# A change to a kernel

A Trainium2 kernel in raw Bass. Each change is traced through the code before it is run; then its result is given, and at the end why.

## The inputs

From the reference program:

~~~python
kernel_name = 'mk_hybrid_d1_jaxref_r4_16d077'
~~~

The reference program's inputs, by name, type and shape:

~~~text
L0_attn_a_x: float32 [16, 512, 512]
L0_attn_a_Wq: float32 [512, 512]
L0_attn_a_Wk: float32 [512, 512]
L0_attn_a_Wv: float32 [512, 512]
L0_attn_a_Wbeta: float32 [16, 512]
L0_attn_a_Wg1: float32 [32, 512]
L0_attn_a_Wg2: float32 [512, 32]
L0_attn_a_g_norm: float32 [512]
L0_attn_a_Wo: float32 [512, 512]
L0_attn_b_Wq: float32 [512, 512]
L0_attn_b_Wk: float32 [128, 512]
L0_attn_b_Wv: float32 [128, 512]
L0_attn_b_memory: float32 [128, 128]
L0_attn_b_memory_norm: float32 [128, 1]
L0_attn_b_memory_weight: float32 [1]
L0_ffn_W: float32 [512, 512]
L0_ffn_b: float32 [512]
L0_ffn_lora_A: float32 [8, 16, 512]
L0_ffn_lora_B: float32 [8, 512, 16]
L0_ffn_gate_w: float32 [8, 512]
L0_ffn_gate_b: float32 [8]
~~~

## The kernel

This version passes the check below. Parts that the changes do not touch are left out, as marked.

~~~python
from contextlib import ExitStack
import concourse.bass as bass
from concourse import mybir
F32 = mybir.dt.float32
F32R = mybir.dt.float32r
ALU = mybir.AluOpType
ACT = mybir.ActivationFunctionType
AX = mybir.AxisListType
P = 128
KT = 4
D = P * KT
H = 16
HD = D // H
HPT = P // HD
SPAN = 256
TS = SPAN // P
C = 64
NB = 32
LN_EPS = 1e-5
EPS = 1e-6
def split3(pe, out, a_hi, a_lo, b_hi, b_lo, first, last):
    pe.matmul(out, a_hi, b_hi, start=first, stop=False)
    pe.matmul(out, a_hi, b_lo, start=False, stop=False)
    return pe.matmul(out, a_lo, b_hi, start=False, stop=last)
def delta_rule_layer(nc, dims, x_in, w_main, w_gb, w_g2, g_norm, ident_in, masks_in, ones_in, out):
    NBATCH, SEQ = dims
    SPB = SEQ // SPAN
    tri_dram = nc.dram_tensor("tri_dram", [TS * 4, H, NB, NB], F32, kind="Internal").ap()
    beta_dram = nc.dram_tensor("beta_dram", [TS * 4, H, NB], F32, kind="Internal").ap()
    inv_dram = nc.dram_tensor("inv_dram", [TS * 4, H, NB, NB], F32, kind="Internal").ap()
    with ExitStack() as ctx:
        def sb(name, shape, dt=F32):
            return ctx.enter_context(nc.sbuf_tensor(name, shape, dt))
        def sem(name):
            return ctx.enter_context(nc.semaphore(name))
        bank = [ctx.enter_context(nc.psum_tensor(f"span_bank{n}", [P, 512], F32)) for n in range(8)]
        BA, BB, BC, BD = bank[0], bank[1], bank[2], bank[3]
        NW = 4
        w_hi = sb("w_hi", [P, NW, KT, D], F32R)
# ... lines 40 to 46 stand in the diff
        head_ones = sb("head_ones", [P, P])
        eps_t = sb("eps_t", [P, 1])
        minus_half = sb("minus_half", [P, TS])
        ln_eps = sb("ln_eps", [P, TS])
        x_sp = sb("x_sp", [P, TS, D])
        x_res = sb("x_res", [P, TS, D])
# ... lines 53 to 56 left out
        x_hi = sb("x_hi", [P, KT, SPAN], F32R)
        x_lo = sb("x_lo", [P, KT, SPAN], F32R)
        sq = sb("sq", [P, KT, SPAN])
        r_norm = sb("r_norm", [P, KT, SPAN])
# ... lines 61 to 73 stand in the diff
        uw = sb("uw", [P, TS, H, 2 * HD])
        gt = sb("gt", [P, 2, TS, KT, HD])
        state = sb("state", [P, SPB * 4 + 1, KT * HD])
        o_hi = sb("o_hi", [P, KT, SPAN], F32R)
        o_lo = sb("o_lo", [P, KT, SPAN], F32R)
        og_both = sb("og_both", [P, 2, KT, SPAN])
        og, og_sq = og_both[:, 0, :, :], og_both[:, 1, :, :]
        rhs2 = og_both[:, :, :, :].rearrange("p c g i -> p (c g i)").rearrange("p (t h e) -> p t h e", t=TS, h=H)
        w_in = sem("w_in"); w_split = sem("w_split"); c_in = sem("c_in"); pool_consts = sem("pool_consts"); dve_consts = sem("dve_consts")
# ... lines 83 to 89 stand in the diff
        gate_proj = sem("gate_proj"); gate_ready = sem("gate_ready")
        ktok = sem("ktok"); rhs_k_ready = sem("rhs_k_ready")
        kk_ready = sem("kk_ready"); tri_ready = sem("tri_ready")
        tri_out = sem("tri_out"); lane_in = sem("lane_in"); inv_ready = sem("inv_ready")
        inv_out = sem("inv_out"); inv_in = sem("inv_in")
        u0_mm = sem("u0_mm"); u0_ready = sem("u0_ready"); p_mm = sem("p_mm"); rhs2_ready = sem("rhs2_ready")
        u1_mm = sem("u1_mm"); uw_ready = sem("uw_ready")
        mw_mm = sem("mw_mm"); qeff_ready = sem("qeff_ready"); gt_mm = sem("gt_mm"); gt_ready = sem("gt_ready")
        chain_mm = sem("chain_mm"); state_ready = sem("state_ready")
        o_mm = sem("o_mm"); og_ready = sem("og_ready"); sq2_ready = sem("sq2_ready"); ms_ready = sem("ms_ready")
        ro_ready = sem("ro_ready"); ogn_ready = sem("ogn_ready"); ohi_ready = sem("ohi_ready"); olo_ready = sem("olo_ready")
        wo_mm = sem("wo_mm"); x2_ready = sem("x2_ready"); x2_stored = sem("x2_stored")
        dve_own = sem("dve_own"); ln_ready = sem("ln_ready"); ln2_ready = sem("ln2_ready"); pool_own = sem("pool_own")
        x_rows = x_in.rearrange("b (s t p) d -> b s p t d", p=P, t=TS)
        out_rows = out.rearrange("b (s t p) d -> b s p t d", p=P, t=TS)
        def at(b, s, per, k):
            return b * (SPB * per) + (s * per + k)
# ... lines 107 to 120 left out
        def _(sp):
            sp.sem_inc(x2_ready, CREDIT)
            sp.sem_inc(x2_stored, STORE_CREDIT)
            for n in range(NW):
                if n:
                    sp.wait_ge(w_split, 2 * n)
# ... lines 127 to 133 stand in the diff
            sp.dma_start(gnorm_half[:, :], g_norm).then_inc(c_in, 16)
# ... lines 135 to 141 stand in the diff
                        i0 = NB * (pb % 2)
                        sp.dma_start(tri_dram[t * 4 + pb].rearrange("h j i -> j h i"),
                                     tri[NB * pb:NB * pb + NB, s, t, :, :, i0:i0 + NB].rearrange("j g e i -> j (g e) i")
                                     ).then_inc(tri_out, 16)
                sp.wait_ge(beta_out, at(b, s, 16, 16))
                sp.dma_start(lane_b[:, :], beta_dram.rearrange("u h i -> (u h) i")).then_inc(lane_in, 16)
                sp.wait_ge(tri_out, at(b, s, 16 * TS * 4, 16 * TS * 4))
                sp.dma_start(lane_t[:, :, :], tri_dram.rearrange("u h j i -> (u h) j i")).then_inc(lane_in, 16)
            def from_lanes(b, s):
                sp.wait_ge(inv_ready, at(b, s, 1, 1))
                sp.dma_start(inv_dram.rearrange("u h j i -> (u h) j i"), lane_t[:, :, :]).then_inc(inv_out, 16)
                sp.wait_ge(inv_out, at(b, s, 16, 16))
                for t in range(TS):
                    for pb in range(4):
                        sp.dma_start(inv_b[NB * pb:NB * pb + NB, t, :, :],
# ... lines 157 to 163 left out
            def begin(first, second, third):
                to_lanes(*first)
                from_lanes(*first)
                to_lanes(*second)
# ... lines 168 to 180 left out
        def _(pool):
# ... lines 182 to 186 left out
            pool.wait_ge(c_in, 80)
# ... lines 188 to 192 left out
            def output_lo(b, s):
                for t in range(TS):
                    cols = slice(P * t, P * t + P)
                    pool.wait_ge(ohi_ready, at(b, s, TS, t + 1))
                    pool.tensor_tensor(o_lo[:, :, cols], og[:, :, cols], o_hi[:, :, cols].bitcast(F32), ALU.subtract).then_inc(olo_ready, 1)
            def begin(first, second, third):
                inverse_std(*first)
                inverse_std(*second)
# ... lines 201 to 210 left out
        def _(act):
            for n in range(NW):
                act.wait_ge(w_in, 16 * (n + 1))
# ... lines 214 to 219 stand in the diff
                act.dma_start(x_sp[:, :, :], x_rows[b % NBATCH, s]).then_inc(x_loaded, 16)
            def turned(b, s):
                for n in range(2):
                    act.wait_ge(xT_ready, at(b, s, 2, n + 1))
                    act.activation(x_hi[:, 2 * n:2 * n + 2, :], (BA, BD)[n][:, :], ACT.Copy).then_inc(xhi_ready, 1)
            def take_k(b, s, n):
                g = slice(2 * n, 2 * n + 2)
                act.wait_ge(kproj, at(b, s, 2, n + 1))
                act.activation(kq[:, g, 0, :], (BC, BD)[n][:, :].rearrange("p (g i) -> p g i", g=2), ACT.Silu).then_inc(ksilu_ready, 1)
                act.wait_ge(ksilu_ready, at(b, s, 2, n + 1))
# ... lines 230 to 239 stand in the diff
                               ACT.Silu).then_inc(q_ready, 1)
            def take_gate(b, s):
                for n in range(2):
                    act.wait_ge(gate_proj, at(b, s, 2, n + 1))
                    act.activation(gate[:, s, 2 * n:2 * n + 2, :], (BA, BB)[n][:, :], ACT.Tanh, scale=0.5).then_inc(gate_ready, 1)
            def k_inverse_norms(b, s):
# ... lines 246 to 248 left out
                for n in range(2):
                    v = r_norm[:, 2 * n:2 * n + 2, :]
                    act.wait_ge(ln_ready, at(b, s, 2, n + 1))
                    act.activation(v, v, ACT.Exp, scale=-0.5).then_inc(rk_ready, 1)
            def take_v(b, s, t):
                act.wait_ge(vproj, at(b, s, TS, t + 1))
                act.activation(rhs[:, s, t, :, 0:HD], (BA, BB)[t][:, :].rearrange("p (h e) -> p h e", h=H),
                               ACT.Copy).then_inc(v_ready, 1)
            def take_k_rows(b, s):
                for t in range(TS):
                    act.wait_ge(ktok, at(b, s, TS, t + 1))
                    act.activation(rhs[:, s, t, :, HD:2 * HD], (BD, BC)[t][:, :].rearrange("p (h e) -> p h e", h=H),
                                   ACT.Copy).then_inc(rhs_k_ready, 1)
            def take_upper(b, s, q):
                t, n = divmod(q, 2)
                act.wait_ge(u0_mm, at(b, s, 2 * TS, q + 1))
                act.activation(uw[:, t, 8 * n:8 * n + 8, :], bank[4 + q][:, :].rearrange("p (h e) -> p h e", h=8),
                               ACT.Copy).then_inc(u0_ready, 1)
            def take_lower(b, s, q):
                t, n = divmod(q, 2)
                act.wait_ge(u1_mm, at(b, s, 2 * TS, q + 1))
                act.activation(uw[:, t, 8 * n:8 * n + 8, :], bank[4 + q][:, :].rearrange("p (h e) -> p h e", h=8),
                               ACT.Copy).then_inc(uw_ready, 1)
            def take_transition(b, s):
                act.wait_ge(gt_mm, at(b, s, 1, 1))
                for half in range(2):
                    act.activation(gt[:, half, :, :, :].rearrange("p t g e -> p (t g e)"), bank[6 + half][:, 0:SPAN],
                                   ACT.Copy, scale=-1.0).then_inc(gt_ready, 1)
# ... lines 277 to 279 left out
            def output_inverse_rms(b, s):
                for n in range(2):
                    act.wait_ge(ms_ready, at(b, s, 2, n + 1))
                    act.activation(og_sq[:, 2 * n:2 * n + 2, :], bank[4 + n][:, :], ACT.Ln, bias=eps_t[:, 0:1],
                                   scale=1.0 / (4 * HD)).then_inc(ln2_ready, 1)
                for n in range(2):
                    v = og_sq[:, 2 * n:2 * n + 2, :]
                    act.wait_ge(ln2_ready, at(b, s, 2, n + 1))
                    act.activation(v, v, ACT.Exp, scale=-0.5).then_inc(ro_ready, 1)
            def output_hi(b, s):
                act.wait_ge(ogn_ready, at(b, s, KT, KT))
                for t in range(TS):
                    act.activation(o_hi[:, :, P * t:P * t + P], og[:, :, P * t:P * t + P], ACT.Copy).then_inc(ohi_ready, 1)
# ... lines 293 to 350 left out
                    take_v(*further, 1)
                    act.preload_act_table_set(SILU_SET)
            def end(now):
                pass
# ... lines 355 to 361 stand in the diff
            def features(out_ap, w, g):
                for k in range(KT):
                    last = split3(pe, out_ap, w_hi[:, w, k, P * g:P * g + P], w_lo[:, w, k, P * g:P * g + P],
                                  x_hi[:, k, :], x_lo[:, k, :], k == 0, k == KT - 1)
                return last
            def turned(b, s, first=False):
                pe.wait_ge(xn_ready, at(b, s, TS, TS))
                if not first:
                    pe.wait_ge(v_ready, at(b, s, TS, -1))
                    pe.wait_ge(rhs_k_ready, at(b, s, TS, 0))
                for n in range(2):
                    for g in range(2):
                        for t in range(TS):
                            k = 2 * n + g
                            last = pe.transpose((BA, BD)[n][:, SPAN * g + P * t:SPAN * g + P * t + P],
                                                xn[:, t, P * k:P * k + P], ident[:, :])
                    last.then_inc(xT_ready, 1)
            def project_k(b, s, n):
                if n == 0:
                    for part in range(2):
                        pe.wait_ge(xhi_ready, at(b, s, 2, part + 1))
                        pe.wait_ge(xlo_ready, at(b, s, 2, part + 1))
                        for g in range(2):
                            for k in (2 * part, 2 * part + 1):
                                for i, (w, x) in enumerate(((w_hi, x_hi), (w_hi, x_lo), (w_lo, x_hi))):
                                    last = pe.matmul(BC[:, SPAN * g:SPAN * g + SPAN], w[:, 0, k, P * g:P * g + P], x[:, k, :],
                                                     start=part == g == k == i == 0, stop=part == 1 and k == KT - 1 and i == 2,
                                                     skip_group_check=True)
                else:
                    for g in range(2):
                        last = features(BD[:, SPAN * g:SPAN * g + SPAN], 0, 2 * n + g)
                last.then_inc(kproj, 1)
            def project_gb(b, s, first=False):
                if not first:
                    pe.wait_ge(v_ready, at(b, s, TS, 0))
                for k in range(KT):
                    last = split3(pe, BB[0:HD + H, 0:SPAN], gb_hi[:, k, :], gb_lo[:, k, :],
                                  x_hi[:, k, :], x_lo[:, k, :], k == 0, k == KT - 1)
                last.then_inc(gb_proj, 1)
            def project_q(b, s, n):
                if n:
                    pe.wait_ge(ksilu_ready, at(b, s, 2, 1))
                for g in range(2):
                    last = features((BA, BC)[n][:, SPAN * g:SPAN * g + SPAN], 1, 2 * n + g)
# ... lines 406 to 413 left out
                pe.wait_ge(sq_ready, at(b, s, 2, n + 1))
                pe.matmul((BD, BC)[n][:, :], head_ones[:, :], sq[:, 2 * n:2 * n + 2, :],
                          start=True, stop=True).then_inc(ss_ready, 1)
# ... lines 417 to 423 stand in the diff
                        pe.wait_ge(x2_ready, at(*behind, TS, CREDIT + TS))
# ... lines 425 to 431 stand in the diff
                for k in range(KT):
                    last = split3(pe, (BA, BB)[t][:, :], x_hi[:, k, P * t:P * t + P], x_lo[:, k, P * t:P * t + P],
                                  w_hi[:, 2, k, :], w_lo[:, 2, k, :], k == 0, k == KT - 1)
# ... lines 435 to 441 left out
            def triangles(b, s, t):
                for e in range(HPT):
                    if t:
                        pe.wait_ge(tri_ready, at(b, s, TS * HPT, e + 1))
                    rows = slice(HD * e, HD * e + HD)
                    for g in range(KT):
                        for half in range(2):
                            i0 = P * t + C * half
                            last = pe.matmul(bank[4 + e][C * half:C * half + C, 2 * C * g:2 * C * g + 2 * C],
                                             kq[rows, g, 0, i0:i0 + C], kq[rows, g, 0:s + 2:s + 1, i0:i0 + C],
# ... lines 452 to 506 left out
            def query_corrections(b, s):
                pe.wait_ge(uw_ready, at(b, s, 2 * TS, 2 * TS))
                for t in range(TS):
                    for h in range(H):
                        g, e = h // HPT, h % HPT
                        for half in range(2):
                            rows = slice(C * half, C * half + C)
# ... lines 514 to 516 left out
            def transitions(b, s):
                for t in range(TS):
                    for h in range(H):
                        g, e = h // HPT, h % HPT
                        c0 = (t * KT + g) * HD
                        for half in range(2):
                            rows = slice(C * half, C * half + C)
# ... lines 524 to 534 left out
            def without_state(b, s):
                pe.wait_ge(gt_ready, at(b, s, 2, 2))
                for t in range(TS):
                    for h in range(H):
                        g, e = h // HPT, h % HPT
                        for half in range(2):
                            rows = slice(C * half, C * half + C)
                            pe.matmul(outer(2 * t + half, h), uw[rows, t, h, 0:HD], tri[rows, s, t, g, e, C:2 * C],
                                      start=t == 0 and g == 0, stop=False, skip_group_check=True)
            def state_inputs(b, s):
                pe.wait_ge(qeff_ready, at(b, s, 2, 2))
                for t in range(TS):
                    for h in range(H):
                        g = h // HPT
                        for half in range(2):
                            rows = slice(C * half, C * half + C)
                            pe.matmul(onward(2 * t + half, h), rhs[rows, s, t, h, HD:2 * HD], uw[rows, t, h, 0:HD],
                                      start=t == 0 and g == 0, stop=False, skip_group_check=True)
            def chain(b, s, c):
# ... lines 554 to 556 left out
                for h in range(H):
                    g, e = h // HPT, h % HPT
                    r = slice(HD * e, HD * e + HD)
                    last = pe.matmul(onward(c, h), gt[r, half, t, g, :],
                                     state[r, 4 * s + c, HD * g:HD * g + HD], start=False, stop=g == KT - 1, skip_group_check=True)
                last.then_inc(chain_mm, 1)
                for h in range(H):
                    g, e = h // HPT, h % HPT
                    r = slice(HD * e, HD * e + HD)
                    last = pe.matmul(outer(c, h), state[r, 4 * s + c, HD * g:HD * g + HD],
# ... lines 567 to 574 left out
                              start=True, stop=True).then_inc(ms_ready, 1)
            def output(b, s, t, further, ahead):
                if further:
                    if t == 0:
# ... lines 579 to 584 stand in the diff
                        pe.wait_ge(rhs_k_ready, at(*ahead, TS, TS))
                        pe.wait_ge(v_ready, at(*ahead, TS, TS))
                pe.wait_ge(ohi_ready, at(b, s, TS, t + 1))
                pe.wait_ge(olo_ready, at(b, s, TS, t + 1))
                for k in range(KT):
                    last = split3(pe, (BD, BB)[t][:, :], o_hi[:, k, P * t:P * t + P], o_lo[:, k, P * t:P * t + P],
                                  w_hi[:, 3, k, :], w_lo[:, 3, k, :], k == 0, k == KT - 1)
                last.then_inc(wo_mm, 1)
            def begin(first, second, third):
                for span in (first, second):
                    turned(*span, first=span is first)
# ... lines 596 to 598 left out
                    project_gb(*span, first=span is first)
# ... lines 600 to 607 left out
                    if span is second:
# ... lines 609 to 661 left out
        def _(dve):
            for n in range(NW):
                dve.wait_ge(w_split, 2 * n + 1)
                dve.tensor_tensor(w_lo[:, n, :, :].rearrange("p k n -> p (k n)"), stage[:, :],
                                  w_hi[:, n, :, :].rearrange("p k n -> p (k n)").bitcast(F32), ALU.subtract).then_inc(w_split, 1)
# ... lines 667 to 672 stand in the diff
            dve.wait_ge(pool_consts, 4)
            own = [0]
            def mark(ins):
# ... lines 676 to 688 left out
            def normalise(b, s, first=False):
                if not first:
# ... lines 691 to 693 left out
                for t in range(TS):
                    dve.tensor_scalar(xn[:, t, :], x_sp[:, t, :], mv[:, t, 0:1], rstd[:, t:t + 1],
                                      ALU.subtract, ALU.mult).then_inc(xn_ready, 1)
            def split_x(b, s):
                for n in range(2):
# ... lines 699 to 704 stand in the diff
                    dve.wait_ge(rk_ready, at(b, s, 2, n + 1))
                    dve.tensor_tensor(kq[:, g, 0, :], kq[:, g, 0, :], r_norm[:, g, :], ALU.mult).then_inc(k_ready, 1)
            def invert(b, s, columns):
                if columns[0] == 1:
# ... lines 709 to 711 left out
                    mark(dve.scalar_tensor_tensor(lane_t[:, :, :], lane_t[:, :, :], -1.0,
                                                  lane_b[:, :].rearrange("p (o i) -> p o i", o=1).to_broadcast([P, NB, NB]),
                                                  ALU.mult, ALU.mult))
                for m in columns:
                    n = NB - 1 - m
                    prod = lane_p[:, 0:m * n].rearrange("p (j i) -> p j i", j=m)
                    dve.wait_ge(dve_own, own[0])
                    mark(dve.tensor_tensor(prod, lane_t[:, 0:m, m:m + 1].to_broadcast([P, m, n]),
                                           lane_t[:, m:m + 1, m + 1:NB].to_broadcast([P, m, n]), ALU.mult))
                    dve.wait_ge(dve_own, own[0])
                    mark(dve.tensor_tensor(lane_t[:, 0:m, m + 1:NB], lane_t[:, 0:m, m + 1:NB], prod, ALU.add))
                if columns[-1] == NB - 2:
                    dve.wait_ge(dve_own, own[0])
                    mark(dve.tensor_tensor(lane_t[:, :, :], lane_t[:, :, :],
                                           lane_b[:, :].rearrange("p (j o) -> p j o", o=1).to_broadcast([P, NB, NB]), ALU.mult))
                    dve.wait_ge(dve_own, own[0])
                    dve.tensor_copy(lane_t[:, :, :].rearrange("p j i -> p (j i)")[:, 0:NB * NB:NB + 1],
# ... lines 729 to 736 left out
            def correct_lower(b, s, q, behind):
# ... lines 738 to 742 left out
                dve.tensor_tensor(rhs2[:, t, hs, :], rhs[:, s, t, hs, :],
                                  bank[4 + q][:, :].rearrange("p (h e) -> p h e", h=8),
                                  ALU.subtract).then_inc(rhs2_ready, 1)
# ... lines 746 to 772 left out
            def add_residual(b, s, t):
                if t == 0:
                    dve.wait_ge(res_loaded, at(b, s, 16, 16))
                dve.wait_ge(wo_mm, at(b, s, TS, t + 1))
                dve.tensor_tensor(x_res[:, t, :], x_res[:, t, :], (BD, BB)[t][:, :], ALU.add).then_inc(x2_ready, 1)
            def begin(first, second, third):
# ... lines 779 to 789 stand in the diff
                normalise(*third)
                invert(*first, range(1, NB - 1))
                clear_marks()
            COLUMNS = dict(split=range(1, 2), product=range(2, 5), under=range(5, 12), queries=range(12, 15), transitions=range(15, 23),
                           inputs=range(23, 26), chain0=range(26, 27), chain1=range(27, 28), chain2=range(28, 29),
                           values=range(29, NB - 1))
            def step(behind, now, ahead, further, beyond):
# ... lines 797 to 805 left out
                correct_lower(*now, 2, behind)
                correct_lower(*now, 3, behind)
                if further:
# ... lines 809 to 814 stand in the diff
                invert_ahead("transitions")
                if behind:
                    add_residual(*behind, 1)
                invert_ahead("inputs")
                advance(*now, 0)
                invert_ahead("chain0")
                advance(*now, 1)
                invert_ahead("chain1")
# ... lines 823 to 839 left out
DH = D // (NQ * NKV)
# ... lines 841 to 847 left out
NH = NQ * NKV
SCORE_LAG = 7
# ... lines 850 to 866 left out
def token_layers(nc, dims, x2_in, w_ffn, b_ffn, lora_b, gate_b, w_q, w_kv, mem_aug_in, mem_w_in, ident_in, rank_mask_in, sel_in, head_rows_in, out):
    NBATCH, SEQ = dims
    NT = SEQ // P
    with ExitStack() as ctx:
        def sb(name, shape, dt=F32):
            return ctx.enter_context(nc.sbuf_tensor(name, shape, dt))
        def sem(name):
            return ctx.enter_context(nc.semaphore(name))
# ... lines 875 to 938 left out
        w_in = sem("row_w_in"); w_hi_done = sem("row_w_hi"); w_lo_done = sem("row_w_lo"); c_in = sem("row_c_in")
        pool_consts = sem("row_pool_consts"); mem_consts = sem("mem_consts")
        x_loaded = [sem("row_x_loaded0"), sem("row_x_loaded1")]
        x_stored = sem("row_x_stored")
        of_norm = lambda name: [sem(f"{name}_{f}") for f in ("ffn0", "attn", "ffn1")]
        of_ffn = lambda name: [sem(f"{name}_{f}") for f in ("ffn0", "ffn1")]
        var_ready = of_norm("row_var"); var_eps_ready = sem("row_var_eps"); rstd_ready = of_norm("row_rstd"); xn_ready = of_norm("row_xn")
# ... lines 946 to 950 left out
        q_mm = sem("q_mm"); qhi_ready = sem("row_qhi"); qlo_ready = sem("row_qlo"); qrelu_ready = sem("qrelu_ready"); qexpm_ready = sem("qexpm_ready"); qelu_ready = sem("qelu_ready")
        k_mm = sem("row_k_mm"); khi_ready = sem("row_khi"); klo_ready = sem("row_klo"); v_mm = sem("row_v_mm"); vT_ready = sem("vT_ready")
        vtok_mm = sem("vtok_mm"); v_ready = sem("row_v_ready")
        ksel_mm = sem("ksel_mm"); keven_ready = sem("keven_ready"); kodd_ready = sem("kodd_ready"); qsel_mm = sem("qsel_mm"); qstack_ready = sem("qstack_ready")
        mem_mm = sem("mem_mm"); amem_ready = sem("amem_ready"); amem_added = sem("amem_added")
        max_mm = sem("max_mm"); max_ready = sem("max_ready"); maxT_mm = sem("maxT_mm"); shift_ready = sem("shift_ready"); shift_in = sem("shift_in")
        score_mm = sem("score_mm"); exp_ready = sem("exp_ready"); av_mm = sem("av_mm"); av_ready = sem("av_ready")
        avT_mm = sem("avT_mm"); avn_ready = sem("avn_ready"); adot_added = sem("adot_added"); dve_own = sem("row_dve_own")
        x2_rows = x2_in.rearrange("b (t p) d -> b p t d", p=P)
        out_rows = out.rearrange("b (t p) d -> b p t d", p=P)
        def at(b, per, k):
            return b * per + k
# ... lines 963 to 1008 left out
        def _(sp):
# ... lines 1010 to 1013 left out
            for dst, src in ((mem_aug, mem_aug_in), (mem_w, mem_w_in), (bias_bc, b_ffn), (gate_b_bc, gate_b),
                             (ident2, ident_in)):
                sp.dma_start(dst[:, :], src).then_inc(c_in, 16)
            sp.dma_start(head_rows[:, :, :].rearrange("p h c -> p (h c)"), head_rows_in).then_inc(c_in, 16)
            sp.dma_start(rank_mask[:, :, :].rearrange("p e j -> p (e j)"), rank_mask_in).then_inc(c_in, 16)
# ... lines 1019 to 1043 left out
        def _(pool):
# ... lines 1045 to 1048 left out
            pool.wait_ge(c_in, 112)
# ... lines 1050 to 1093 left out
        def _(act):
            for n, (dst, size) in enumerate(((wf_hi, KT * FW), (lb_hi, D), (wq_hi, KT * D), (wkv_hi, KT * 2 * DKV), (sel, (2 * HP + 2) * P))):
                act.wait_ge(w_in, 16 * (n + 1))
                d2 = dst[:, :] if n == 1 else dst[:, :, :].rearrange("p k n -> p (k n)")
                act.activation(d2, stage[:, 0:size], ACT.Copy).then_inc(w_hi_done, 1)
            act.wait_ge(c_in, 112)
            act.activation(mem_w[:, :], mem_w[:, :], ACT.Tanh, scale=0.5).then_inc(mem_consts, 1)
            def norm_hi(b, f, t):
                act.wait_ge(xT_ready[f], at(b, NT, t + 1))
                act.activation(x_hi[:, :, P * t:P * t + P], ps[:, TURN_BANK[f][t], :].rearrange("p (k i) -> p k i", k=KT),
                               ACT.Copy).then_inc(xhi_ready[f], 1)
            def take_xa(b, f, c, t):
                act.wait_ge((left_mm, right_mm)[c][f], at(b, NT, t + 1))
                act.activation(xa[f][:, t, ER // 2 * c:ER // 2 * (c + 1)],
                               ps[:, (LEFT_BANK[f], RIGHT_BANK[f])[c][t], D // 2:D // 2 + ER // 2], ACT.Copy).then_inc(xa_ready[f], 1)
# ... lines 1109 to 1111 left out
            def take_xat(b, f):
                act.wait_ge(xaT_mm[f], at(b, 1, 1))
                act.activation(xat_hi[:, :], ps[:, XAT_BANK[f], :], ACT.Copy).then_inc(xathi_ready[f], 1)
# ... lines 1115 to 1121 left out
            def attention(b, following):
                def take_q(n):
                    act.activation(q_hi[:, n, :], ps[:, 4 + n, :], ACT.Copy).then_inc(qhi_ready, 1)
# ... lines 1125 to 1130 left out
                def q_pair(m):
                    act.wait_ge(qsel_mm, at(b, NQ * HP, m + 1))
                    act.activation(q_stack[:, m, :], ps[:, (HP + m) % STACK_BANKS, :], ACT.Copy).then_inc(qstack_ready, 1)
# ... lines 1134 to 1145 left out
                for g in range(NH + OUT_LAG):
                    for j in range(2):
                        first = 1 + 2 * g + j
# ... lines 1149 to 1152 left out
                        for m, h, tt in scores_of(g, j):
# ... lines 1154 to 1162 left out
                            act.activation(probs[:, h % PROBS, tt, :], ps[:, m % STACK_BANKS, :], ACT.Exp,
                                           scale=float(DH) ** -0.5).then_inc(exp_ready, 1)
                        quad, i = divmod(g - MAXT_LAG, 4)
                        if j == 1 and i == 0 and 0 <= quad < QUADS:
# ... lines 1167 to 1169 left out
                            act.activation(shift[:, :], ps[0:4, bank_of("maxT", quad), :], ACT.Copy, scale=-1.0).then_inc(shift_ready, 1)
# ... lines 1171 to 1174 left out
                        if (i, j) == (NT - 1, 0) and 0 <= quad < QUADS:
# ... lines 1176 to 1178 left out
                            act.activation(av_sb[:, :], ps[:, 6, :], ACT.Copy).then_inc(av_ready, 1)
                if following:
                    take_xa(following, 0, 0, NT - 1)
            def between(b, following):
# ... lines 1183 to 1201 left out
                if following is not None:
                    act.wait_ge(v_mm, at(following, 1, 1))
                    act.activation(vT, ps[:, V_BANK, :], ACT.Copy).then_inc(vT_ready, 1)
# ... lines 1205 to 1208 left out
                if following is not None:
# ... lines 1210 to 1212 left out
                    act.activation(k_hi[:, :], ps[:, K_BANK, :], ACT.Copy).then_inc(khi_ready, 1)
            in_order(begin, attention, between)
        @block.tensor
        def _(pe):
            pe.wait_ge(w_lo_done, 4)
            pe.wait_ge(w_hi_done, 5)
            pe.wait_ge(c_in, 112)
# ... lines 1220 to 1372 left out
            def attention(b, following):
# ... lines 1374 to 1397 left out
                def maximum(g, st):
# ... lines 1399 to 1404 left out
                    rows = rows_of(kv, g >= SCORE_LAG)
                    pe.matmul(ps[:, bank, :], q_stack[rows, qt, P * st:P * st + P], k_stack[rows, kv, :],
                              start=True, stop=True).then_inc(max_mm, 1)
                def score(m, h, tt):
# ... lines 1409 to 1415 left out
                    rows = rows_of(kv, h != NH - SCORE_LAG)
# ... lines 1417 to 1432 left out
                for g in range(NH + OUT_LAG):
                    for j in range(2):
                        now = scores_of(g, j)
                        first = 1 + 2 * g + j
# ... lines 1437 to 1489 left out
        def _(dve):
            for n, (lo, hi, size) in enumerate(((wf_lo, wf_hi, KT * FW), (lb_lo, lb_hi, D), (wq_lo, wq_hi, KT * D),
# ... lines 1492 to 1494 left out
                dve.tensor_tensor(flat(lo), stage[:, 0:size], flat(hi).bitcast(F32), ALU.subtract).then_inc(w_lo_done, 1)
# ... lines 1496 to 1500 left out
            dve.wait_ge(c_in, 112)
# ... lines 1502 to 1513 left out
            def normalise(b, f, t):
                dve.wait_ge(var_ready[f], at(b, NT, t + 1))
                dve.wait_ge(rstd_ready[f], at(b, NT, t + 1))
                dve.tensor_scalar(xn[f][t], xs[:, b % 2, t, :], mv[:, f, t, 0:1], rstd[:, f, t:t + 1],
                                  ALU.subtract, ALU.mult).then_inc(xn_ready[f], 1)
# ... lines 1519 to 1533 left out
            def norm_lo(b, f, t):
                dve.wait_ge(xhi_ready[f], at(b, NT, t + 1))
                dve.tensor_tensor(x_lo[:, :, P * t:P * t + P], ps[:, TURN_BANK[f][t], :].rearrange("p (k i) -> p k i", k=KT),
                                  x_hi[:, :, P * t:P * t + P].bitcast(F32), ALU.subtract).then_inc(xlo_ready[f], 1)
            def take_left(b, f, t):
# ... lines 1539 to 1543 left out
                dve.tensor_tensor(x2, x2, ps[:, LEFT_BANK[f][t], 0:D // 2], ALU.add).then_inc(left_added[f], 1)
            def take_right(b, f, t):
# ... lines 1546 to 1548 left out
                dve.tensor_tensor(x2, x2, ps[:, RIGHT_BANK[f][t], 0:D // 2], ALU.add).then_inc(right_added[f], 1)
            def gates(b, f):
# ... lines 1551 to 1558 left out
                dve.tensor_tensor(lpf, lgf, lmaxf.rearrange("p (t o) -> p t o", o=1).to_broadcast([P, NT, NE]),
                                  ALU.subtract).then_inc(ldiff_ready[f], 1)
# ... lines 1561 to 1584 left out
            def take_xat(b, f):
                dve.wait_ge(xathi_ready[f], at(b, 1, 1))
                dve.tensor_tensor(xat_lo[:, :], ps[:, XAT_BANK[f], :], xat_hi[:, :].bitcast(F32), ALU.subtract).then_inc(xatlo_ready[f], 1)
# ... lines 1588 to 1607 left out
            def attention(b, following):
                def take_q_lo(n):
                    dve.wait_ge(qhi_ready, at(b, NQ, n + 1))
                    dve.tensor_tensor(q_lo[:, n, :], ps[:, 4 + n, :], q_hi[:, n, :].bitcast(F32), ALU.subtract).then_inc(qlo_ready, 1)
# ... lines 1612 to 1676 left out
            def between(b, following):
# ... lines 1678 to 1710 left out
                if following is not None:
# ... lines 1712 to 1714 left out
                    dve.tensor_tensor(k_lo[:, :], ps[:, K_BANK, :], k_hi[:, :].bitcast(F32), ALU.subtract).then_inc(klo_ready, 1)
            in_order(begin, attention, between)
def kernel(L0_attn_a_x, L0_attn_a_Wq, L0_attn_a_Wk, L0_attn_a_Wv, L0_attn_a_Wbeta, L0_attn_a_Wg1, L0_attn_a_Wg2, L0_attn_a_g_norm,
# ... lines 1718 to 1722 left out
    def by_input(w):
        w = np.asarray(w)
        o, d = w.shape
        return np.ascontiguousarray(w.T.reshape(d // P, P, o).transpose(1, 0, 2).reshape(P, -1))
    def on_all(v):
        v = np.asarray(v).reshape(1, -1)
        return np.ascontiguousarray(np.broadcast_to(v, (P, v.shape[1])))
    j = np.arange(C)
    causal = np.concatenate([j[:, None] < j[None, :], j[:, None] <= j[None, :]], 1).astype(np.float32)
    e = np.arange(NE)
    sel = np.zeros((4, 2, DH, 2, 4, DH), np.float32)
    for kind, parts in enumerate(((0, 2), (1,), (0, 1), (2,))):
        for part in parts:
            sel[kind, :, :, :, part] = np.eye(2 * DH, dtype=np.float32).reshape(2, DH, 2, DH)
    sel = sel.reshape(4, 2 * DH, P).transpose(1, 0, 2)
    q_sel = np.zeros((NKV // 2, 2 * DH, 2, NKV // 2, P), np.float32)
    for pair in range(NKV // 2):
        q_sel[pair, :, :, pair] = sel[:, 0:2]
    sel = np.concatenate([q_sel.reshape(P, NKV * P), np.tile(sel[:, 2:4].reshape(2 * DH, 2 * P), (NKV // 2, 1))], 1)
    row = np.arange(P)
    head_rows = np.stack([np.stack([row // 64 == e, row == 64 * e + 3 * DH], 1) for e in range(2)], 1).astype(np.float32).reshape(P, 4)
    x = np.ascontiguousarray(np.asarray(L0_attn_a_x))
    w_f, lora_a, gate_w = np.asarray(L0_ffn_W), np.asarray(L0_ffn_lora_A).reshape(ER, D), np.asarray(L0_ffn_gate_w)
    arrays = {
# ... lines 1747 to 1753 stand in the diff
        "in_head_ones": np.kron(np.eye(HPT), np.ones((HD, HD))).astype(np.float32),
        "in_w_ffn": by_input(np.concatenate([w_f[:D // 2], lora_a[:ER // 2], gate_w, w_f[D // 2:], lora_a[ER // 2:]], 0)),
        "in_b_ffn": on_all(L0_ffn_b),
        "in_lora_b": np.ascontiguousarray(np.asarray(L0_ffn_lora_B).transpose(0, 2, 1).reshape(ER, D)),
        "in_gate_b": on_all(L0_ffn_gate_b),
        "in_w_q": by_input(L0_attn_b_Wq),
        "in_w_kv": by_input(np.concatenate([np.asarray(L0_attn_b_Wk), np.asarray(L0_attn_b_Wv)], 0)),
        "in_mem_aug": np.concatenate([np.asarray(L0_attn_b_memory), np.asarray(L0_attn_b_memory_norm)], 1),
# ... lines 1762 to 1764 left out
        "in_rank_mask": on_all(e[None, :] < e[:, None]).astype(np.float32),
    }
    arrays = {k: np.ascontiguousarray(v) for k, v in arrays.items()}
# ... lines 1768 to 1772 left out
    delta_rule_layer(nc, dims, a["in_x"], a["in_w_main"], a["in_w_gb"], a["in_w_g2"], a["in_g_norm"], a["in_ident"],
# ... lines 1774 to 1778 left out
~~~

## The check

Each version is built for the chip and then run in the instruction-level simulator with its race detector on. The run must end, and the outputs must be finite and agree with the reference within bounds. A version can fail by a data race, a semaphore race, a deadlock, NaN or inf, wrong values, a read of memory that it has not written, or a refusal by the build. The simulator fills memory that was never written with NaN and refuses most reads of bytes that still belong to an earlier tile. The race detector takes semaphore waits and drains, with what follows from them, as order. Queue order serves between TensorE's matmuls and transposes, except in the row-tile case below; on another engine it does not order a compute instruction's write after an earlier compute instruction's read, whatever the distance. It also counts as data races, when nothing orders them, two engines on one PSUM bank and 32-partition quadrant, reads included; two matmuls from different row tiles of one tiling mode into one bank and quadrant; and two Pool instructions in which different Q7 cores both read or both write the same 16 partitions, the cores being counted from each operand's start partition. A wait on an engine's compute instruction covers its earlier compute instructions. Most reads of SBUF or PSUM bytes last written under another tensor's name are refused, padding included.

## Change 1, to the kernel above

~~~diff
--- before.py
+++ after.py
@@ -40,7 +40,7 @@
         w_lo = sb("w_lo", [P, NW, KT, D], F32R)
         gb_hi = sb("gb_hi", [P, KT, HD + H], F32R)
         gb_lo = sb("gb_lo", [P, KT, HD + H], F32R)
-        g2 = sb("g2", [HD, D])
+        g2 = sb("g2", [3 * HD, D], F32R)
         gnorm_half = sb("gnorm_half", [P, KT])
         ident = sb("ident", [P, P])
         masks = sb("masks", [P, 2 * C])
@@ -61,13 +61,14 @@
         xn = r_norm[:, :, :].rearrange("p g i -> p (g i)").rearrange("p (t d) -> p t d", t=TS)
         kq = sb("kq", [P, KT, 1 + SPB, SPAN])
         q_eff = sb("q_eff", [P, KT, SPAN])
-        g1_beta = sb("g1_beta", [HD + H, SPAN])
-        g1, beta_t = g1_beta[0:HD, :], g1_beta[HD:HD + H, :]
+        g1 = sb("g1", [3 * HD, SPAN], F32R)
+        beta_t = sb("beta_t", [H, SPAN])
         gate = sb("gate", [P, SPB, KT, SPAN])
         rhs = sb("rhs", [P, SPB, TS, H, 2 * HD])
         tri = sb("tri", [P, SPB, TS, KT, HPT, 2 * C])
         stage = tri[:, 0, :, :, :, :].rearrange("p t g e i -> p (t g e i)")[:, 0:KT * D]
         lane_t = sb("lane_t", [P, NB, NB])
+        g2_raw = lane_t[0:3 * HD, :, :].rearrange("p j i -> p (j i)")[:, 0:D]
         lane_b = sb("lane_b", [P, NB])
         lane_p = sb("lane_p", [P, NB // 2 * (NB // 2 - 1)])
         inv_b = sb("inv_b", [P, TS, H, NB])
@@ -83,7 +84,7 @@
         x_loaded = sem("x_loaded"); var_ready = sem("var_ready"); rstd_ready = sem("rstd_ready")
         xn_ready = sem("xn_ready"); xT_ready = sem("xT_ready"); xhi_ready = sem("xhi_ready")
         xlo_ready = sem("xlo_ready"); kproj = sem("kproj"); ksilu_ready = sem("ksilu_ready")
-        gb_proj = sem("gb_proj"); g1_ready = sem("g1_ready")
+        gb_proj = sem("gb_proj"); g1_ready = sem("g1_ready"); g1_lo_ready = sem("g1_lo_ready")
         beta_ready = sem("beta_ready"); beta_out = sem("beta_out"); res_loaded = sem("res_loaded")
         qproj = sem("qproj"); q_ready = sem("q_ready"); vproj = sem("vproj"); v_ready = sem("v_ready")
         sq_ready = sem("sq_ready"); ss_ready = sem("ss_ready"); rk_ready = sem("rk_ready"); k_ready = sem("k_ready")
@@ -127,7 +128,7 @@
                 sp.dma_start(stage[:, :], w_main[n]).then_inc(w_in, 16)
             sp.wait_ge(w_split, 2 * NW)
             sp.dma_start(stage[:, 0:KT * (HD + H)], w_gb).then_inc(w_in, 16)
-            sp.dma_start(g2[:, :], w_g2).then_inc(c_in, 16)
+            sp.dma_start(g2_raw, w_g2).then_inc(c_in, 16)
             sp.dma_start(ident[:, :], ident_in).then_inc(c_in, 16)
             sp.dma_start(masks[:, :], masks_in).then_inc(c_in, 16)
             sp.dma_start(head_ones[:, :], ones_in).then_inc(c_in, 16)
@@ -135,7 +136,7 @@
             def to_lanes(b, s):
                 sp.wait_ge(beta_ready, at(b, s, 1, 1))
                 sp.dma_start(beta_dram.rearrange("u h i -> h u i"),
-                             beta_t.rearrange("h (u i) -> h u i", i=NB)).then_inc(beta_out, 16)
+                             beta_t[:, :].rearrange("h (u i) -> h u i", i=NB)).then_inc(beta_out, 16)
                 for t in range(TS):
                     sp.wait_ge(tri_ready, at(b, s, TS * HPT, HPT * (t + 1)))
                     for pb in range(4):
@@ -214,6 +215,8 @@
                 act.activation(w_hi[:, n, :, :].rearrange("p k n -> p (k n)"), stage[:, :], ACT.Copy).then_inc(w_split, 1)
             act.wait_ge(w_in, 16 * (NW + 1))
             act.activation(gb_hi[:, :, :].rearrange("p k n -> p (k n)"), stage[:, 0:KT * (HD + H)], ACT.Copy).then_inc(w_split, 1)
+            act.wait_ge(c_in, 80)
+            act.activation(g2[:, :], g2_raw, ACT.Copy).then_inc(w_split, 1)
             act.wait_ge(pool_consts, 4)
             SILU_SET, LN_EXP_SET = "silu_and_others", "natural_log_exp_and_others"
             def load_x(b, s):
@@ -230,10 +233,12 @@
                 act.activation(sq[:, g, :], kq[:, g, 0, :], ACT.Square).then_inc(sq_ready, 1)
             def take_gb(b, s, first=False):
                 act.wait_ge(gb_proj, at(b, s, 1, 1))
-                act.activation(g1, BB[0:HD, 0:SPAN], ACT.Copy).then_inc(g1_ready, 1)
+                act.activation(g1[0:HD, :], BB[0:HD, 0:SPAN], ACT.Copy).then_inc(g1_ready, 1)
                 if not first:
                     act.wait_ge(beta_out, at(b, s, 16, 0))
-                act.activation(beta_t, BB[HD:HD + H, 0:SPAN], ACT.Tanh, scale=0.5).then_inc(beta_ready, 1)
+                act.activation(beta_t[:, :], BB[HD:HD + H, 0:SPAN], ACT.Tanh, scale=0.5).then_inc(beta_ready, 1)
+                act.wait_ge(g1_ready, at(b, s, 2, 1))
+                act.activation(g1[2 * HD:3 * HD, :], g1[0:HD, :].bitcast(F32), ACT.Copy).then_inc(g1_ready, 1)
             def take_q(b, s, n):
                 act.wait_ge(qproj, at(b, s, 2, n + 1))
                 act.activation(kq[:, 2 * n:2 * n + 2, 1 + s, :], (BA, BC)[n][:, :].rearrange("p (g i) -> p g i", g=2),
@@ -355,7 +360,7 @@
             over_spans(act, begin, step, end)
         @block.tensor
         def _(pe):
-            pe.wait_ge(w_split, 2 * (NW + 1))
+            pe.wait_ge(w_split, 2 * (NW + 2))
             pe.wait_ge(c_in, 80)
             pe.wait_ge(pool_consts, 4)
             pe.wait_ge(dve_consts, 1)
@@ -417,7 +422,8 @@
             def project_gate(b, s, n, behind=None):
                 if n == 0:
                     pe.wait_ge(q_ready, at(b, s, 2, 1))
-                    pe.wait_ge(g1_ready, at(b, s, 1, 1))
+                    pe.wait_ge(g1_ready, at(b, s, 2, 2))
+                    pe.wait_ge(g1_lo_ready, at(b, s, 1, 1))
                 else:
                     pe.wait_ge(beta_ready, at(b, s, 1, 1))
                     if behind:
@@ -425,7 +431,7 @@
                 for g in range(2):
                     f = 2 * n + g
                     last = pe.matmul((BA, BB)[n][:, SPAN * g:SPAN * g + SPAN], g2[:, P * f:P * f + P],
-                                     g1, start=True, stop=True)
+                                     g1[:, :], start=True, stop=True)
                 last.then_inc(gate_proj, 1)
             def project_v(b, s, t):
                 pe.wait_ge(gate_ready, at(b, s, 2, t + 1))
@@ -579,6 +585,7 @@
                         pe.wait_ge(ksilu_ready, at(*further, 2, 2))
                     else:
                         pe.wait_ge(beta_ready, at(*further, 1, 1))
+                        pe.wait_ge(g1_lo_ready, at(*further, 1, 1))
                 elif t == 0:
                     pe.wait_ge(x2_ready, at(b, s, TS, CREDIT))
                     if ahead:
@@ -667,6 +674,9 @@
             dve.wait_ge(w_split, 2 * NW + 1)
             dve.tensor_tensor(gb_lo[:, :, :].rearrange("p k n -> p (k n)"), stage[:, 0:KT * (HD + H)],
                               gb_hi[:, :, :].rearrange("p k n -> p (k n)").bitcast(F32), ALU.subtract).then_inc(w_split, 1)
+            rows = slice(2 * HD, 3 * HD)
+            dve.wait_ge(w_split, 2 * NW + 3)
+            dve.tensor_tensor(g2[rows, :], g2_raw[rows, :], g2[rows, :].bitcast(F32), ALU.subtract).then_inc(w_split, 1)
             dve.wait_ge(c_in, 80)
             dve.tensor_scalar(gnorm_half[:, :], gnorm_half[:, :], 0.5, None, ALU.mult).then_inc(dve_consts, 1)
             dve.wait_ge(dve_consts, 1)
@@ -699,6 +709,9 @@
                     dve.wait_ge(xhi_ready, at(b, s, 2, n + 1))
                     dve.tensor_tensor(x_lo[:, 2 * n:2 * n + 2, :], (BA, BD)[n][:, :].rearrange("p (g i) -> p g i", g=2),
                                       x_hi[:, 2 * n:2 * n + 2, :].bitcast(F32), ALU.subtract).then_inc(xlo_ready, 1)
+            def split_g1(b, s):
+                dve.wait_ge(g1_ready, at(b, s, 2, 1))
+                dve.tensor_tensor(g1[HD:2 * HD, :], BB[0:HD, 0:SPAN], g1[0:HD, :].bitcast(F32), ALU.subtract).then_inc(g1_lo_ready, 1)
             def normalise_k(b, s):
                 for n in range(2):
                     g = slice(2 * n, 2 * n + 2)
@@ -779,11 +792,13 @@
                 statistics(*first)
                 normalise(*first, first=True)
                 split_x(*first)
+                split_g1(*first)
                 statistics(*second)
                 normalise_k(*first)
                 triangles(*first)
                 normalise(*second)
                 split_x(*second)
+                split_g1(*second)
                 statistics(*third)
                 normalise_k(*second)
                 triangles(*second)
@@ -809,6 +824,8 @@
                     statistics(*beyond)
                 invert_ahead("under")
                 correct_queries(*now)
+                if further:
+                    split_g1(*further)
                 invert_ahead("queries")
                 if behind:
                     add_residual(*behind, 0)
@@ -1747,7 +1764,7 @@
         "in_x": x,
         "in_w_main": np.stack([by_input(w) for w in (L0_attn_a_Wk, L0_attn_a_Wq, L0_attn_a_Wv, L0_attn_a_Wo)]),
         "in_w_gb": by_input(np.concatenate([np.asarray(L0_attn_a_Wg1), np.asarray(L0_attn_a_Wbeta)], 0)),
-        "in_w_g2": np.ascontiguousarray(np.asarray(L0_attn_a_Wg2).T),
+        "in_w_g2": np.ascontiguousarray(np.concatenate([np.asarray(L0_attn_a_Wg2).T] * 3, 0)),
         "in_g_norm": np.ascontiguousarray(np.asarray(L0_attn_a_g_norm).reshape(KT, P).T),
         "in_ident": np.eye(P, dtype=np.float32),
         "in_masks": np.concatenate([causal, causal], 0),
~~~

### Trace

1. The hunks, in order.
   - `g2` becomes `[3*HD, D]` F32R, that is [96, 512], since HD = 512/16 = 32.
   - `g1_beta` is split into `g1` [96, 256] F32R and `beta_t` [16, 256]; `g2_raw` is a [96, 512] view of `lane_t`.
   - Semaphore `g1_lo_ready` is new.
   - The `w_g2` DMA goes to `g2_raw`, and the beta store uses `beta_t[:, :]`.
   - ACT gains the `g2` copy, behind `c_in` 80 and incrementing `w_split`.
   - `take_gb` writes `g1[0:32]`, `beta_t` and `g1[64:96]`; `g1_ready` now counts 2 per span.
   - PE waits `w_split` 12; `project_gate` waits `g1_ready` (2,2) and `g1_lo_ready`, with a 96-row contraction.
   - `output` at t=1 with `further` also waits `g1_lo_ready`.
   - DVE gains the `g2[64:96]` residue and `split_g1`, called twice in `begin` and once in `step`.
   - The host stacks Wg2.T three times.

2. Is the arithmetic right? `g2` rows 0:64 hold hi and rows 64:96 hold raw minus hi. `g1` holds hi, lo, hi. The contraction gives hi·hi + hi(g2)·lo(g1) + lo(g2)·hi(g1), the same three terms as `split3`. The lo of `g1` is `BB[0:HD, 0:SPAN]` minus `g1[0:HD, :]`, both at the same channels. The host array is (96, 512), matching `g2_raw`. Values close.

3. Are the operands legal?
   - `g2_raw` is rows 0:96 of `lane_t`, whose row has 1024 elements, cut to 512: in bounds.
   - The DVE residue has two SBUF inputs, both starting at partition 64, so the quadrant hazard in the Trainium skill's VectorE page does not arise.
   - `split_g1` has one PSUM and one SBUF input, both at partition 0, with output at 32. Only one tensor comes from PSUM, which the skill's PSUM page allows.
   - ACT moves partitions 32:48 to 0:16, and 0:32 to 64:96. All starts are multiples of 32. The VectorE page's hold model lets input and output quadrants be set separately; for ACT the Trainium skill states no bar.
   - Both matmul operands are F32R, and every writer of `g1` and `g2` writes through an F32R output, as `w_hi` and `w_lo` are written.
   - M=128 and N=256 at 4 bytes is 1 KiB, inside one bank.

4. The count on `w_split`. The weight loop gives 8. ACT's `gb_hi` gives the ninth. ACT's `g2` copy and DVE's `gb_lo` may then land in either order. Can DVE's `wait_ge(w_split, 2 * NW + 1)` = 9 be met by another increment? ACT adds `gb_hi` before `g2`, on a strict FIFO queue, and DVE's own `gb_lo` stands behind this wait. Only `gb_hi` can make 9. DVE's next wait is 11, and only 11 increments exist before the residue, so it needs all of them, `g2` included. PE's 12 needs the residue too. No increment can stand in for another.

5. Can the preamble hang? SP sends five c_in DMAs (g2, ident, masks, head_ones, gnorm) = 80, after `w_split` 8 only. ACT waits 80 after `gb_hi`, and DVE waits 11 after `gb_lo`. Neither holds SP. Closed.

6. Who else touches `lane_t`? The first `to_lanes` overwrites it, after `beta_ready` 1. That comes from ACT after `gb_proj`, from PE behind `w_split` 12, so after both reads of `g2_raw`. Later `lane_t` reads see DMA data of the full [128, 32, 32]. Whether Pool writes `lane_t` in lines 182 to 192 is left out. No printed line does.

7. `take_gb`, span 0, `at` per 2. ACT's first `g1` write gives `g1_ready` 1, beta gives `beta_ready` 1, ACT waits 1, and the copy gives 2. DVE's `split_g1` waits 1; PE's gate waits 2 and `g1_lo_ready` 1. Span 1: 3 and 4, lo 2. A last span i: 2i+1, 2i+2, i+1. All `g1_ready` increments are on ACT in order, so each wait has one meaning.

8. Is there a bank conflict on BB? DVE reads BB partitions 0:32 while ACT may read `BB[HD:HD + H, ...]`, partitions 32:48. ACT's read of 0:32 ended before DVE started, by `g1_ready`. The rest is a different quadrant of the bank, which the PSUM page measures as clean. ACT's third instruction is SBUF only.

9. Who overwrites BB next? In `begin`, the gate with n=1 writes BB, but n=0 stands earlier in PE's queue and has waited on `g1_lo_ready`. In `step`, `output` t=1 writes `(BD, BB)[1]` for the behind span; the added `pe.wait_ge(g1_lo_ready, at(*further, 1, 1))` covers DVE's read. `project_v` into BB follows `gate_ready`. Closed.

10. Is `g1` rewritten too early? Span i+1's writes on ACT follow its `gb_proj`. If PE's gate of span i precedes that, the gate matmul, DVE's split read and ACT's copy of span i are all covered, because the gate waited on lo and on (2,2). DVE's write of rows 32:64 follows the same chain through `g1_ready`. The PE call order is partly in omitted lines, but `project_gb` waits `v_ready` at (b,s,TS,0), the previous span's v, which itself lies behind `gate_ready`. That closes it. `beta_t` is guarded by `beta_out` as before.

11. Does the new DVE wait close a cycle? In `begin`, `split_g1(first)` needs `project_gb(first)`, whose inputs come from `split_x(first)` just before. `split_g1(second)` also needs `beta_out` of first, which SP issues on `beta_ready` before any `tri_ready` wait.
    In `step`, the call stands after `correct_queries(*now)` and before `add_residual(*behind, 0)`. The second residual needs `output` t=1, which waits on `beta_ready` of `further`, so `take_gb(further)` had to run before `advance(*now, 0)` already. What is new is that it must run without `add_residual(*behind, 0)` or columns 12 to 22. Those columns signal nothing outside DVE in the printed code. `x2_ready` of t=0 is awaited in the printed code by a gate, or by `output` when no `further` exists; a PE gate of `further` comes after its `g1`. The `step` orders of PE and ACT are left out, so a residual chance of a stall stays there.

12. Space: `g2` keeps 2048 bytes per partition, and `g1` plus `beta_t` take 2048 where 1024 stood, so growth is 1 KiB. With SPB = 2 the printed tensors come to: weights 69120; constants 1552; x_sp to r_norm 24576; kq 12288; q_eff 4096; g1 and beta 2048; gate 8192; rhs 16384; tri 32768; lanes and inv_b 9280; uw 8192; gt 2048; state 4608; o_hi and o_lo 8192; og_both 8192. Sum 211536. The usable space is about 208 KiB, which leaves about 1,300 for the small statistics tensors. Lines 53 to 56 are not printed, so the sum is only indicative; it fits.

13. Weighing. No printed line gives a fault. The riskiest new access is DVE's read of BB in `split_g1` against PE's `output` t=1; it is closed by `pe.wait_ge(g1_lo_ready, at(*further, 1, 1))`. What remains is the unseen step order (a hang) and the tight space. The forecast is a pass.

Verdict before the run: it passes the check (chance of passing: 82 in 100).

### Result

The version passed the check.

## Why change 1 passed

A near version failed with a data race:

~~~text
PsumBankConflict: PSUM bank conflict (core 0): DVE READ(span_bank1) and the earlier Activation READ(span_bank1) both use PSUM bank 1, partitions 0-31, and nothing orders them: the earlier instruction is Activation instruction #16 and engine DVE is only synchronized with Activation instructions through #15.
Prior Instruction I-1392 : ACT Activation out=[dt.float32r@g1_set+16384:[[256, 32], [1, 256]]] in=[dt.float32@span_bank1_set:[[512, 32], [1, 256]], 0, 1, 0] func=ActivationFunctionType.Copy  update:S[g1_ready]++1
[cut]
~~~

From that version to this one:

~~~diff
--- before.py
+++ after.py
@@ -235,8 +235,9 @@
                 act.wait_ge(gb_proj, at(b, s, 1, 1))
                 act.activation(g1[0:HD, :], BB[0:HD, 0:SPAN], ACT.Copy).then_inc(g1_ready, 1)
-                act.activation(g1[2 * HD:3 * HD, :], BB[0:HD, 0:SPAN], ACT.Copy).then_inc(g1_ready, 1)
                 if not first:
                     act.wait_ge(beta_out, at(b, s, 16, 0))
                 act.activation(beta_t[:, :], BB[HD:HD + H, 0:SPAN], ACT.Tanh, scale=0.5).then_inc(beta_ready, 1)
+                act.wait_ge(g1_ready, at(b, s, 2, 1))
+                act.activation(g1[2 * HD:3 * HD, :], g1[0:HD, :].bitcast(F32), ACT.Copy).then_inc(g1_ready, 1)
             def take_q(b, s, n):
                 act.wait_ge(qproj, at(b, s, 2, n + 1))
@@ -585,4 +586,5 @@
                     else:
                         pe.wait_ge(beta_ready, at(*further, 1, 1))
+                        pe.wait_ge(g1_lo_ready, at(*further, 1, 1))
                 elif t == 0:
                     pe.wait_ge(x2_ready, at(b, s, TS, CREDIT))
@@ -823,10 +825,10 @@
                 invert_ahead("under")
                 correct_queries(*now)
+                if further:
+                    split_g1(*further)
                 invert_ahead("queries")
                 if behind:
                     add_residual(*behind, 0)
                 invert_ahead("transitions")
-                if further:
-                    split_g1(*further)
                 if behind:
                     add_residual(*behind, 1)
~~~

The weakest place is `BB[0:HD, 0:SPAN]`, bank 1, partitions 0-31, which both ACT and `split_g1` on DVE read. The printed `take_gb` lets ACT read it once for `g1`: `act.activation(g1[0:HD, :], BB[0:HD, 0:SPAN], ACT.Copy).then_inc(g1_ready, 1)`. DVE waits `g1_ready` at (b,s,2,1), so that read has ended. The remaining ACT read, `BB[HD:HD + H, 0:SPAN]`, sits in partitions 32-47, another quadrant. The third band comes from SBUF: `act.activation(g1[2 * HD:3 * HD, :], g1[0:HD, :].bitcast(F32), ACT.Copy)`, behind ACT's own wait on `g1_ready`.

The near version took that band from `BB[0:HD, 0:SPAN]` again. The message shows it: I-1392 writes `g1` at +16384 with row step 256, which is row 64 = `2 * HD`, from `span_bank1`. It is Activation #16, while DVE is synchronized only through #15, likely the first copy. The DVE read is likely `split_g1`. The rule, that two engines on one bank and quadrant need order even for reads, comes from the stated check and the message; the Trainium skill's PSUM page says the same of the chip. A chip run of either version: not run.

The trace in hindsight. The forecast was right. Step 8 decided it: one ACT read of partitions 0-31, ended before DVE's, and an SBUF source for the third band. Step 11 is false in "`split_g1(second)` also needs `beta_out` of first": it waits `g1_ready` 3, and the second `take_gb` increments that before its `beta_out` wait. Its conclusion does not depend on this. The sum of step 12 recounts to 211536 for the tensors it lists, but it is false that these are all the printed tensors: `eps_t`, `minus_half` and `ln_eps` are left out, 4, 8 and 8 bytes per partition before any padding, which makes 211556 and still leaves about 1,300. The pass settles the doubts over left-out lines for these inputs: Pool and `lane_t` in step 6, the call order in steps 9 and 10, the `step` order in 11, and the space in 12.

To carry over. When a second engine begins to read a PSUM tile that another engine already reads, count every read of that bank and quadrant after the semaphore value the second engine waits for; a repeat of the data is safer taken from the SBUF copy.
